# A change to a kernel

A Trainium2 kernel in Tile. Each change is traced through the code before it is run; then its result is given, and at the end why.

## The inputs

From the reference program:

~~~python
kernel_name = 'mk_decoder_postln_d1_seqx_r2_0d2d95'
~~~

The reference program's inputs, by name, type and shape:

~~~text
x: float32 [8, 512, 512]
ctx_1024: float32 [8, 512, 512]
mask_BxS2_bf1: bool [8, 512]
L0_attn_ln_w: float32 [512]
L0_attn_ln_b: float32 [512]
L0_attn_in_proj_w: float32 [512, 2048]
L0_attn_conv_w: float32 [1024, 4]
L0_attn_conv_b: float32 [1024]
L0_attn_x_proj_w: float32 [1024, 64]
L0_attn_dt_proj_w: float32 [32, 1024]
L0_attn_dt_proj_b: float32 [1024]
L0_attn_A_log: float32 [1024, 16]
L0_attn_D_param: float32 [1024]
L0_attn_out_proj_w: float32 [1024, 512]
L0_attn_res_scale: float32 [1]
L0_xattn_Wq: float32 [512, 512]
L0_xattn_bq: float32 [512]
L0_xattn_Wk: float32 [512, 512]
L0_xattn_bk: float32 [512]
L0_xattn_Wv: float32 [512, 512]
L0_xattn_bv: float32 [512]
L0_xattn_Wo: float32 [512, 512]
L0_xattn_bo: float32 [512]
L0_ffn_wg: float32 [32, 512]
L0_ffn_w1: float32 [32, 512, 512]
L0_ffn_w2: float32 [32, 512, 512]
L0_ffn_w3: float32 [32, 512, 512]
L0_ffn_sw1: float32 [512, 512]
L0_ffn_sw2: float32 [512, 512]
L0_ffn_sw3: float32 [512, 512]
~~~

## The kernel

This version passes the check below. Parts that the changes do not touch are left out, as marked.

~~~python
from contextlib import ExitStack
import concourse.bass as bass
import concourse.tile as tile
from concourse import mybir
from concourse.masks import make_identity
F32 = mybir.dt.float32
I32 = mybir.dt.int32
U8 = mybir.dt.uint8
AF = mybir.ActivationFunctionType
ALU = mybir.AluOpType
AX = mybir.AxisListType
PSUM = bass.MemoryType.PSUM
DRAM = bass.MemoryType.DRAM
P = 128
B, S, D = 8, 512, 512
DC = D // P
EPS = 1e-5
LN_EXP = "natural_log_exp_and_others"
DI = 1024
NST = 16
RANK = 32
CC = DI // P
T = 256
NT_ = T // P
NG = 4
HP = P // 2
NPB = 3
NH = 16
HD = 32
SC = S // P
E = 32
K = 4
G = 8
EG = E // G
LG = 4
N = B * S
CAP = int(1.25 * N * K / E)
SLOTS = E * CAP
CJ = CAP // P
HALF = CAP // 2
ROW = D + E + 1
def rsqrt(nc, pool, var, n, name):
    v = pool.tile([P, n], F32, tag=f"{name}v")
    nc.vector.tensor_scalar(v, var, EPS, None, ALU.add)
    r = pool.tile([P, n], F32, tag=f"{name}r")
    nc.scalar.activation(r, v, AF.Ln)
    nc.scalar.activation(r, r, AF.Exp, scale=-0.5)
    m = pool.tile([P, n], F32, tag=f"{name}m")
# ... lines 49 to 51 left out
    o = pool.tile([P, n], F32, tag=f"{name}o")
    nc.vector.tensor_tensor(o, r, m, ALU.mult)
    return o
def layernorm(nc, pool, tiles, outs, name):
    n = len(tiles)
    mv = pool.tile([P, n, 2], F32, tag=f"{name}mv")
    for j, t in enumerate(tiles):
        st = pool.tile([P, 6], F32, tag=f"{name}st")
        nc.vector.bn_stats(st, t)
        nc.vector.bn_aggr(mv[:, j, :], st)
    r = rsqrt(nc, pool, mv[:, :, 1], n, name)
    less = pool.tile([P, n], F32, tag=f"{name}less")
    nc.vector.scalar_tensor_tensor(less, mv[:, :, 0], -1.0, r, ALU.mult, ALU.mult)
    for j, (t, o) in enumerate(zip(tiles, outs)):
        nc.scalar.activation(o, t, AF.Identity, bias=less[:, j : j + 1], scale=r[:, j : j + 1])
def layers(ctx, tc, a, x1d, filld, based, xbuf):
    nc = tc.nc
    cp = ctx.enter_context(tc.tile_pool(name="l_const", bufs=1))
    sm = ctx.enter_context(tc.tile_pool(name="l_small", bufs=2))
    gm = ctx.enter_context(tc.tile_pool(name="l_gate", bufs=1))
    p1 = ctx.enter_context(tc.tile_pool(name="l_p1", bufs=1))
    p2 = ctx.enter_context(tc.tile_pool(name="l_p2", bufs=2))
    p3 = ctx.enter_context(tc.tile_pool(name="l_p3", bufs=2))
    bcp = ctx.enter_context(tc.tile_pool(name="l_bc", bufs=4))
    dp = ctx.enter_context(tc.tile_pool(name="l_dram", bufs=2, space=DRAM))
    psm = ctx.enter_context(tc.tile_pool(name="l_psm", bufs=2, space=PSUM))
    psy = ctx.enter_context(tc.tile_pool(name="l_psy", bufs=1, space=PSUM))
    pss = ctx.enter_context(tc.tile_pool(name="l_pss", bufs=2, space=PSUM))
    pso = ctx.enter_context(tc.tile_pool(name="l_pso", bufs=1, space=PSUM))
    ident = cp.tile([P, P], F32, name="l_ident")
    make_identity(nc, ident)
    twice = cp.tile([P, HP], F32, name="l_twice")
    nc.vector.tensor_tensor(twice, ident[:, 0:HP], ident[:, HP:P], ALU.add)
    def const(name, shape, src):
        t = cp.tile(shape, F32, name=f"l_{name}")
        nc.sync.dma_start(t, src)
        return t
    def rows(w):
        return w.rearrange("(c p) f -> p c f", p=P)
    lnw = const("lnw", [P, DC], a["ln_w"])
    lnb = const("lnb", [P, DC], a["ln_b"])
    cw = const("cw", [P, CC, 4], rows(a["conv_w"]))
# ... lines 94 to 97 left out
    dpar = const("dpar", [P, CC], a["D_param"])
    rs = const("rs", [P, 1], a["res_scale"].partition_broadcast(P))
    aneg = cp.tile([P, CC, 2, NST // NG, NG // 2], F32, name="l_aneg")
# ... lines 101 to 110 left out
    conv_tail = cp.tile([P, CC, 3], F32, name="l_conv_tail")
    state = cp.tile([P, CC, NST // NG, NG], F32, name="l_state")
    nothing = cp.tile([P, NG, 1], F32, name="l_nothing")
    nc.gpsimd.memset(nothing, 0.0)
    das = [cp.tile([P, NG, T + 1], F32, name=f"l_da{i}") for i in range(2)]
# ... lines 116 to 121 left out
    bo = const("bo", [P, D], a["bo"].partition_broadcast(P))
    wg = const("wg", [P, DC, E], rows(a["wg"]))
    ones = cp.tile([P, P], F32, name="l_ones")
    nc.gpsimd.memset(ones, 1.0)
    before = cp.tile([P, P], F32, name="l_before")
# ... lines 127 to 129 left out
    lower = cp.tile([P, G, G], F32, name="l_lower")
# ... lines 131 to 139 left out
    early = cp.tile([P, SC, E], F32, name="l_early")
# ... lines 141 to 143 left out
    first = cp.tile([P, SC, E], F32, name="l_first")
    nc.gpsimd.iota(
        first, pattern=[[0, SC], [CAP, E]], base=-SLOTS, channel_multiplier=0, allow_small_or_imprecise_dtypes=True
    )
    taken = cp.tile([P, SC + 1, E], F32, name="l_taken")
    nc.gpsimd.memset(taken, 0.0)
    qas, kas = [], []
    for i in range(NPB):
        qas.append(cp.tile([P, S], F32, name=f"l_qa{i}"))
        kas.append(cp.tile([P, S], F32, name=f"l_ka{i}"))
# ... lines 154 to 156 left out
    va = cp.tile([P, SC, NH // 2, 3 * HD], F32, name="l_va")
    nc.gpsimd.memset(va[:, :, :, HD : 2 * HD], 1.0)
    mu8 = p3.tile([P, D], F32, tag="row", name="mu8").bitcast(U8)[0:B, 0:S]
    nc.sync.dma_start(mu8, a["mask"])
    fl = p3.tile([P, D], F32, tag="row", name="fl")
    nc.vector.tensor_copy(fl[0:B, :], mu8)
    nc.vector.tensor_scalar(fl[0:B, :], fl[0:B, :], -1.0, 1e8, ALU.add, ALU.mult)
    nc.sync.dma_start(filld, fl[0:B, :])
    def big(tag, name):
        return p1.tile([P, SC * (ROW if tag == "s1" else D)], F32, tag=tag, name=name)
    def quad(tag, name):
        return big(tag, name)[:, 0 : DC * S].rearrange("p (c t) -> p c t", c=DC)
    zero = big("s3", "zero")[:, 0:ROW]
    nc.gpsimd.memset(zero, 0.0)
    nc.gpsimd.iota(zero.bitcast(I32)[:, D + E :], pattern=[[0, 1]], base=N, channel_multiplier=1)
    nc.sync.dma_start(based[N : N + P, :], zero[:, 0:D])
    def clear(e):
        nc.sync.dma_start(
            xbuf[e * CAP : (e + 1) * CAP, :].rearrange("(j p) d -> p j d", p=P),
            zero.unsqueeze(1).to_broadcast([P, CJ, ROW]),
        )
    def pieces():
        w_in, w_out = rows(a["in_proj_w"]), rows(a["out_proj_w"])
        xs = [w_in[:, :, 2 * q * P : 2 * (q + 1) * P] for q in range(CC // 2)]
        zs = [w_in[:, :, DI + 2 * q * P : DI + 2 * (q + 1) * P] for q in range(CC // 2)]
        outs = [w_out[:, 2 * q : 2 * q + 2, :] for q in range(CC // 2)]
        n = B * (S // T)
        order = list(xs)
        for i in range(n):
            order += (outs if i else []) + zs + (xs if i + 1 < n else [])
        order += outs
        got = None
        for src in order + [None]:
            nxt = None
            if src is not None:
                nxt = p2.tile([P, 4 * 2 * P], F32, tag="wm", name="wm").rearrange(
                    "p (c f) -> p c f", c=src.shape[1]
                )
                nc.sync.dma_start(nxt, src)
            if got is not None:
                yield got
            got = nxt
    piece = pieces()
    def load_x(b, t, f):
        f["xt"] = xt = p1.tile([P, NT_, D], F32, tag="xt", name="xt")
        nc.sync.dma_start(xt, a["x"][b, t * T : (t + 1) * T, :].rearrange("(j p) d -> p j d", p=P))
    def norm_x(f):
        xt = f["xt"]
        xs = [xt[:, j, :] for j in range(NT_)]
        layernorm(nc, sm, xs, xs, "ln1")
    def flip_x(q, f):
        if q == 0:
            f["xnT"], f["xs"] = p1.tile([P, DC, T], F32, tag="xnT", name="xnT"), {}
        xn, xnT = f["xt"], f["xnT"]
        ps = psm.tile([P, 2, T], F32, tag="mm", name="ps_t")
        for i in range(2):
            dc = 2 * q + i
            for j in range(NT_):
                nc.tensor.transpose(ps[:, i, j * P : (j + 1) * P], xn[:, j, dc * P : (dc + 1) * P], ident)
        def scaled():
            for i in range(2):
                dc = 2 * q + i
                nc.scalar.activation(
                    xnT[:, dc, :], ps[:, i, :], AF.Identity, bias=lnb[:, dc : dc + 1], scale=lnw[:, dc : dc + 1]
                )
        return scaled
    def project(f, name):
        w = next(piece)
        ps = psm.tile([P, 2, T], F32, tag="mm", name=name)
        for i in range(2):
            for dc in range(DC):
                nc.tensor.matmul(
                    ps[:, i, :],
                    w[:, dc, i * P : (i + 1) * P],
                    f["xnT"][:, dc, :],
                    start=(dc == 0),
                    stop=(dc == DC - 1),
                )
        return ps
    def convolve(t, q, f):
        c0 = 2 * q
        ps = project(f, "ps_x")
        def first_tap():
            xp = p1.tile([P, 2, T + 3], F32, tag="xp", name="xp")
            if t == 0:
                nc.gpsimd.memset(xp[:, :, 0:3], 0.0)
            else:
                nc.gpsimd.tensor_copy(xp[:, :, 0:3], conv_tail[:, c0 : c0 + 2, :])
            nc.scalar.copy(xp[:, :, 3:], ps)
            if t < S // T - 1:
                nc.gpsimd.tensor_copy(conv_tail[:, c0 : c0 + 2, :], xp[:, :, T : T + 3])
            f["xs"][q] = xs = p2.tile([P, 2, T], F32, tag="xs", name="xs", bufs=6)
            for i in range(2):
                c = c0 + i
                nc.scalar.activation(
                    xs[:, i, :], xp[:, i, 0:T], AF.Identity, bias=cb[:, c : c + 1], scale=cw[:, c, 0:1]
                )
            def other_taps():
                for i in range(2):
                    acc = xs[:, i, :]
                    for k in range(1, 4):
                        nc.vector.scalar_tensor_tensor(
                            acc, xp[:, i, k : k + T], cw[:, c0 + i, k : k + 1], acc, ALU.mult, ALU.add
                        )
            return other_taps
        return first_tap
    def gate_x(q, f):
        if q == 0:
            f["zs"] = p1.tile([P, CC, T], F32, tag="zs", name="zs")
        ps = project(f, "ps_z")
        return lambda: nc.scalar.copy(f["zs"][:, 2 * q : 2 * q + 2, :], ps) and None
    def silu(*tiles):
        for v in tiles:
            tc.keep_in_program_order(nc.scalar.activation(v, v, AF.Silu))
        tc.keep_in_program_order(nc.scalar.preload_act_table_set(LN_EXP))
    def x_proj(f):
        psd = psm.tile([P, 2, T], F32, tag="mm", name="ps_d")
        for c in range(CC):
            nc.tensor.matmul(
                psd[0:64, 0, :], w_x[:, c, :], f["xs"][c // 2][:, c % 2, :], start=(c == 0), stop=(c == CC - 1)
            )
        def spill():
            f["xd"] = xd = p1.tile([64, T], F32, tag="xd", name="xd")
            nc.scalar.copy(xd, psd[0:64, 0, :])
            f["scr"] = scr = dp.tile([2 * NST, T], F32, tag="scr", name="scr")
            nc.sync.dma_start(scr, xd[RANK : RANK + 2 * NST, :])
        return spill
    def bcast(f, g):
        got = []
        for r0 in (g * NG, NST + g * NG):
            t = bcp.tile([P, NG // 2, T], F32, tag="bc", name="bc")
            for r in range(2):
                n0 = r0 + r * NG // 2
                nc.sync.dma_start(
                    t[r * HP : (r + 1) * HP], f["scr"][n0 : n0 + NG // 2, :].partition_broadcast(HP)
                )
            got.append(t.unsqueeze(1).to_broadcast([P, 2, NG // 2, T]))
        return got
    def prepare(q, f):
        ps = psm.tile([P, 2, T], F32, tag="mm", name="ps_dt")
        for i in range(2):
            c = 2 * q + i
            nc.tensor.matmul(
                ps[:, i, :], w_dt[:, c * P : (c + 1) * P], f["xd"][0:RANK, :], start=True, stop=True
            )
        def exponentials():
            u = p1.tile([P, 2, T], F32, tag="u", name="u")
            dt = p1.tile([P, 2, T], F32, tag="dt", name="dt")
            for i in range(2):
                c = 2 * q + i
                nc.scalar.activation(u[:, i, :], ps[:, i, :], AF.Abs, bias=b_dt[:, c : c + 1])
                nc.scalar.activation(dt[:, i, :], ps[:, i, :], AF.Relu, bias=b_dt[:, c : c + 1])
            nc.scalar.activation(u, u, AF.Exp, scale=-1.0)
            l = p1.tile([P, 2, T], F32, tag="l", name="l")
            nc.scalar.activation(l, u, AF.Ln, bias=1.0)
            w = dtx = p1.tile([P, 2, T], F32, tag="dtx", name="dtx")
            nc.scalar.activation(w, u, AF.Identity, bias=1.0)
            def both():
                nc.vector.scalar_tensor_tensor(w, w, -1.0, u, ALU.add, ALU.subtract)
                nc.vector.tensor_tensor(l, l, w, ALU.subtract)
                nc.vector.tensor_tensor(dt, dt, l, ALU.add)
                nc.vector.tensor_tensor(dtx, dt, f["xs"][q], ALU.mult)
                for i in range(2):
                    c = 2 * q + i
                    nc.scalar.activation(
                        f["xs"][q][:, i, :], f["xs"][q][:, i, :], AF.Identity, scale=dpar[:, c : c + 1]
                    )
                f["ready", q] = []
                for src in (dt, dtx):
                    to = p2.tile([P, 2, 2, T], F32, tag=f"both{len(f['ready', q])}", name="both")
                    for r in range(2):
                        for j in range(2):
                            nc.sync.dma_start(to[r * HP : (r + 1) * HP, :, j, :], src[j * HP : (j + 1) * HP])
                    f["ready", q].append(to)
            return both
        return exponentials
    def decays(c, g, dt, da):
        for n in range(NG):
            j, m = n // 2, n % 2
            nc.scalar.activation(da[:, n, 1:], dt[:, c % 2, j, :], AF.Exp, scale=aneg[:, c, j, g, m : m + 1])
    def carry(t, c, g):
        last = state[:, c, g].unsqueeze(2)
        h = p3.tile([P, NG, T + 1], F32, tag="h", name="h", bufs=4)
        nc.scalar.copy(h[:, :, 0:1], last if t else nothing)
        return h
    def scan(t, c, g, dtx, bc, da, h):
        steps = h.rearrange("p (j m) t -> p j m t", j=2)[:, :, :, 1:]
        nc.vector.tensor_tensor(
            steps, dtx[:, c % 2].unsqueeze(2).to_broadcast([P, 2, NG // 2, T]), bc[0], ALU.mult
        )
        flat = h.rearrange("p n t -> p (n t)")
        nc.vector.tensor_tensor_scan(flat, da.rearrange("p n t -> p (n t)"), flat, 0.0, ALU.mult, ALU.add)
        if t < S // T - 1:
            nc.vector.tensor_copy(state[:, c, g].unsqueeze(2), h[:, :, T : T + 1])
    def collect(c, g, h, bc, py, f):
        if g == 0:
            for j in range(2):
                nc.tensor.matmul(
                    py[j * HP : (j + 1) * HP, c % 2, :],
                    ident[:, j * HP : (j + 1) * HP],
                    f["xs"][c // 2][:, c % 2, :],
                    start=(c % 2 == 0),
                    stop=False,
                )
        steps = h.rearrange("p (j m) t -> p j m t", j=2)[:, :, :, 1:]
        nc.vector.tensor_tensor(steps, steps, bc[1], ALU.mult)
        for m in range(NG // 2):
            for j in range(2):
                s = (g, m, c % 2)
                nc.tensor.matmul(
                    py[j * HP : (j + 1) * HP, c % 2, :],
                    twice,
                    h[:, j * 2 + m, 1:],
# ... lines 370 to 372 left out
    def gated(q, f, py):
        f["xs"].pop(q)
        pair = f["zs"][:, 2 * q : 2 * q + 2, :]
        nc.vector.tensor_tensor(pair, pair, py, ALU.mult)
    def twice_x(b, t, f):
        f["o"] = o = p1.tile([P, NT_, D], F32, tag="xt", name="o")
        nc.sync.dma_start(o, a["x"][b, t * T : (t + 1) * T, :].rearrange("(j p) d -> p j d", p=P))
        nc.scalar.mul(o, o, 2.0)
    def back(half, b, t, f):
        if half == 0:
            f["po"] = [psm.tile([P, D], F32, tag="mm", name="po") for j in range(NT_)]
        yg, o, pos = f["zs"], f["o"], f["po"]
        for q in range(half * CC // 4, (half + 1) * CC // 4):
            w = next(piece)
            for j in range(NT_):
                for i in range(2):
                    c = 2 * q + i
                    nc.tensor.matmul(
                        pos[j], yg[:, c, j * P : (j + 1) * P], w[:, i, :], start=(c == 0), stop=(c == CC - 1)
                    )
        if half == 0:
            return
        def norm():
            outs = [o[:, j, :] for j in range(NT_)]
            for j in range(NT_):
                nc.vector.scalar_tensor_tensor(outs[j], pos[j], rs, outs[j], ALU.mult, ALU.add)
            layernorm(nc, sm, outs, outs, "ln2")
            r0 = b * S + t * T
            nc.sync.dma_start(x1d[r0 : r0 + T, :].rearrange("(j p) d -> p j d", p=P), o)
        return norm
    loaded = {}
    def load(name):
        loaded[name] = w = p2.tile([P, DC, D], F32, tag="wa", name="wa")
        nc.sync.dma_start(w, rows(a[name]))
    def new(shape, name):
        return gm.tile([P, SC, *shape], F32, tag=name, name=name)
    def wide(t, shape):
        return t.to_broadcast([P, SC, *shape])
    def pick(b, x2t, x2T, st):
        pl = psm.tile([P, SC, E], F32, tag="mm", name="ps_l")
        for j in range(SC):
            for dc in range(DC):
                nc.tensor.matmul(
                    pl[:, j, :], x2T[:, dc, j * P : (j + 1) * P], wg[:, dc, :], start=(dc == 0), stop=(dc == DC - 1)
                )
        return lambda: choose(b, x2t, pl, st)
    def choose(b, x2t, pl, st):
        m1 = new([1], "g_m1")
        nc.vector.tensor_reduce(m1, pl, AX.X, ALU.max)
        sc = new([E], "g_sc")
        nc.vector.tensor_tensor(sc, pl, wide(m1, [E]), ALU.subtract)
        nc.scalar.activation(sc, sc, AF.Exp)
        nc.vector.tensor_reduce(m1, sc, AX.X, ALU.add)
        nc.vector.reciprocal(m1, m1)
        nc.vector.tensor_tensor(sc, sc, wide(m1, [E]), ALU.mult)
        gs = new([G], "g_gs")
        nc.vector.tensor_reduce(gs.unsqueeze(3), sc.rearrange("p j (g e) -> p j g e", g=G), AX.X, ALU.max)
        rank = new([G], "g_rank")
        square = [P, SC, G, G]
        other = gs.unsqueeze(2).to_broadcast(square)
        own = gs.unsqueeze(3).to_broadcast(square)
        eq = gm.tile(square, F32, tag="g_eq", name="g_eq")
        nc.vector.tensor_tensor(eq, other, own, ALU.is_equal)
        nc.vector.tensor_tensor(eq, eq, lower.unsqueeze(1).to_broadcast(square), ALU.mult)
        gt = gm.tile(square, F32, tag="g_gt", name="g_gt")
        nc.vector.tensor_tensor(gt, other, own, ALU.is_gt)
        nc.vector.tensor_tensor(gt, gt, eq, ALU.add)
        nc.vector.tensor_reduce(rank.unsqueeze(3), gt, AX.X, ALU.add)
        nc.vector.tensor_scalar(rank, rank, float(LG), None, ALU.is_lt)
        kept = rank.unsqueeze(3).to_broadcast([P, SC, G, EG])
        work = new([E], "g_work")
        w4 = work.rearrange("p j (g e) -> p j g e", g=G)
        nc.vector.tensor_tensor(w4, sc.rearrange("p j (g e) -> p j g e", g=G), kept, ALU.mult)
        nc.vector.tensor_scalar(rank, rank, -1.0, None, ALU.add)
        nc.vector.tensor_tensor(w4, w4, kept, ALU.add)
        picked = []
        w = new([K], "g_w")
        for k in range(K):
            nc.vector.tensor_reduce(w[:, :, k : k + 1], work, AX.X, ALU.max)
            oh = gm.tile([P, SC, E], F32, tag=f"g_oh{k}", name="g_oh")
            nc.vector.tensor_tensor(
                oh, work, wide(w[:, :, k : k + 1], [E]), ALU.is_equal
            )
            nc.vector.tensor_tensor(oh, oh, early, ALU.mult)
            m2 = new([1], "g_m2")
            nc.vector.tensor_reduce(m2, oh, AX.X, ALU.max)
# ... lines 459 to 476 left out
    def place(picked, any_, st):
        flat = any_.rearrange("p j e -> p (j e)")
        pbn = psm.tile([P, 2, SC * E], F32, tag="mm", name="ps_b")
        pb, pn = pbn[:, 0, :], pbn[:, 1, :]
        nc.tensor.matmul(pb, before, flat, start=True, stop=True)
        nc.tensor.matmul(pn, ones, flat, start=True, stop=True)
        return lambda: locate(picked, pb, pn, st)
    def locate(picked, pb, pn, st):
        for j in range(SC):
            nc.vector.tensor_tensor(taken[:, j + 1, :], taken[:, j, :], pn[:, j * E : (j + 1) * E], ALU.add)
        pos = new([E], "g_sc")
# ... lines 488 to 499 left out
        st["dest"] = dest = gm.tile([P, SC, K], I32, tag="g_dest", name="dest")
        nc.vector.tensor_scalar(dest, ds_, float(SLOTS), None, ALU.add)
    def send(j, st):
        for k in range(K):
            put = nc.gpsimd.indirect_dma_start(
                out=xbuf,
                out_offset=bass.IndirectOffsetOnAxis(ap=st["dest"][:, j, k : k + 1], axis=0),
                in_=st["x2t"][:, j, :],
                in_offset=None,
                bounds_check=SLOTS - 1,
                oob_is_err=False,
            )
            tc.declare_no_dep(put.ins, group="slots", reason="other slots")
            tc.add_to_no_dep_group("slots", put.ins)
    def units(b):
        st = {}
        todo = []
        def unit(weight):
            return lambda fn: todo.append((weight, fn, False))
        @unit(0)
        def _():
            load("Wv")
            st["cT"] = cT = quad("s2", "cT")
            nc.sync.dma_start(cT, rows(a["ctx"][b]))
            st["mk"] = mk = p1.tile([P, S], U8, tag="mk", name="mk")
            nc.sync.dma_start(mk, a["mask"][b : b + 1, :].to_broadcast([P, S]))
            st["x1T"] = quad("s1", "x1T")
        def fetch(j):
            st["xr", j] = xr = p2.tile([P, D], F32, tag="xr", name="xr")
            nc.sync.dma_start(xr, x1d[b * S + j * P : b * S + (j + 1) * P, :])
        def flip(j):
            xr = st.pop(("xr", j))
            if j + 1 < SC:
                fetch(j + 1)
            ps = psm.tile([P, DC, P], F32, tag="mm", name="ps_tr")
            for dc in range(DC):
                nc.tensor.transpose(ps[:, dc, :], xr[:, dc * P : (dc + 1) * P], ident)
            return lambda: nc.scalar.copy(st["x1T"][:, :, j * P : (j + 1) * P], ps) and None
        def dense(lhs, rhs):
            ps = psm.tile([P, S], F32, tag="mm", name="ps_p")
            for dc in range(DC):
                nc.tensor.matmul(ps, lhs(dc), rhs(dc), start=(dc == 0), stop=(dc == DC - 1))
            return ps
        def values(pc):
            if pc == 0:
                load("Wk")
            w, cT = loaded["Wv"], st["cT"]
            ps = dense(lambda dc: cT[:, dc, pc * P : (pc + 1) * P], lambda dc: w[:, dc, :])
            return lambda: nc.scalar.copy(
                va[:, pc].rearrange("p i (j d) -> p i j d", d=HD)[:, :, 0:3:2, :],
                ps.rearrange("p (i j d) -> p i j d", j=2, d=HD),
            ) and None
        def keys(oc):
            if oc == 0:
                load("Wq")
                st["kT"] = quad("s4", "kT")
            w, cT = loaded["Wk"], st["cT"]
            ps = dense(lambda dc: w[:, dc, oc * P : (oc + 1) * P], lambda dc: cT[:, dc, :])
            return lambda: nc.vector.scalar_tensor_tensor(
                st["kT"][:, oc, :], ps, bk[:, oc : oc + 1], st["mk"], ALU.add, ALU.mult
            ) and None
        def queries(oc):
            if oc == 0:
                load("Wo")
                st["qT"] = quad("s3", "qT")
            w, x1T = loaded["Wq"], st["x1T"]
            ps = dense(lambda dc: w[:, dc, oc * P : (oc + 1) * P], lambda dc: x1T[:, dc, :])
            return lambda: nc.scalar.activation(
                st["qT"][:, oc, :], ps, AF.Identity, bias=bq[:, oc : oc + 1], scale=HD**-0.5
            ) and None
        def spread(i):
            n = (b * NH // 2 + i) % NPB
            st[i] = qa, ka = qas[n], kas[n]
            for j in range(2):
                r0, r1 = (i % 2) * 2 * HD + j * HD, j * 2 * HD
                nc.sync.dma_start(qa[r1 : r1 + HD, :], st["qT"][r0 : r0 + HD, i // 2, :])
                nc.sync.dma_start(ka[r1 : r1 + HD, :], st["kT"][r0 : r0 + HD, i // 2, :])
                nc.sync.dma_start(ka[r1 + HD : r1 + HD + 1, :], filld[b : b + 1, :])
        def maximum(i, lt):
            qa, ka = st[i]
            if lt == 0:
                st["mx", i] = p2.tile([P, SC, 2], F32, tag="mx", name="mx")
            ps = pss.tile([P, 2, S], F32, tag="sc", name="ps_s")
            for j in range(2):
                r = slice(j * 2 * HD, j * 2 * HD + HD + 1)
                nc.tensor.matmul(ps[:, j, :], qa[r, lt * P : (lt + 1) * P], ka[r, :], start=True, stop=True)
            mx = st["mx", i]
            return lambda: nc.vector.tensor_reduce(mx[:, lt, :].unsqueeze(2), ps, AX.X, ALU.max) and None
        def negate(i):
            mx = st.pop(("mx", i))
            pm = psm.tile([P, S], F32, tag="mm", name="ps_m")
            for lt in range(SC):
                nc.tensor.transpose(pm[0:2, lt * P : (lt + 1) * P], mx[:, lt, :], ident)
            def put():
                nm = p3.tile([P, D], F32, tag="row", name="nm")
                nc.scalar.mul(nm[0:2, :], pm[0:2, :], -1.0)
                for j in range(2):
                    r0 = j * 2 * HD + HD + 1
                    nc.sync.dma_start(st[i][0][r0 : r0 + 1, :], nm[j : j + 1, :])
            return put
        def weigh(i, kc):
            qa, ka = st[i]
            ps = pss.tile([P, 2, S], F32, tag="sc", name="ps_t")
            for j in range(2):
                r = slice(j * 2 * HD, j * 2 * HD + HD + 2)
                nc.tensor.matmul(ps[:, j, :], ka[r, kc * P : (kc + 1) * P], qa[r, :], start=True, stop=True)
            def exponentials():
                st["eT", i, kc] = eT = p2.tile([P, 2, S], F32, tag="eT", name="eT")
                nc.scalar.activation(eT, ps, AF.Exp)
            return exponentials
        def gather(i, kc):
            if kc == 0:
                st["po"] = pso.tile([P, S], F32, tag="po", name="po")
# ... lines 613 to 625 left out
            def split():
                raw = p3.tile([P, D], F32, tag="row", name="raw")
                nc.scalar.copy(raw, po)
                if i % 2 == 0:
                    st["total"] = p1.tile([P, S], F32, tag="total", name="total")
                attT, total, oc = st["attT"], st["total"], i // 2
                for j in range(2):
                    r0, r1 = (0, HD) if j == 0 else (3 * HD, 2 * HD)
                    to = slice((i % 2) * 2 * HD + j * HD, (i % 2) * 2 * HD + (j + 1) * HD)
                    nc.sync.dma_start(attT[to, oc, :], raw[r0 : r0 + HD, :])
                    nc.sync.dma_start(total[to, :], raw[r1 : r1 + HD, :])
            return split
        def divide(oc):
            attT, total = st["attT"], st["total"]
            r = p3.tile([P, D], F32, tag="row", name="r")
            nc.scalar.activation(r, total, AF.Ln)
            nc.scalar.activation(r, r, AF.Exp, scale=-1.0)
            nc.vector.tensor_tensor(total, total, r, ALU.mult)
            nc.vector.scalar_tensor_tensor(total, total, -2.0, r, ALU.add, ALU.mult)
            nc.vector.scalar_tensor_tensor(
                attT[:, oc, :], attT[:, oc, :], -1.0, total, ALU.mult, ALU.mult
            )
        def output(lt):
            if lt == 0:
                st["x2t"] = big("s1", "x2t").rearrange("p (j r) -> p j r", j=SC)
                st["x2"] = [st["x2t"][:, j, 0:D] for j in range(SC)]
            xr = st.pop(("xr", lt))
            if lt + 1 < SC:
                fetch(lt + 1)
            w, attT = loaded["Wo"], st["attT"]
            pp = dense(lambda dc: attT[:, dc, lt * P : (lt + 1) * P], lambda dc: w[:, dc, :])
            def add_up():
                nc.vector.tensor_tensor(xr, pp, xr, ALU.add)
                nc.vector.tensor_tensor(st["x2"][lt], xr, bo, ALU.add)
                if lt == SC - 1:
                    layernorm(nc, sm, st["x2"], st["x2"], "ln3")
            return add_up
        def flip2(j):
            if j == 0:
                load("sw3")
                st["x2T"] = quad("s4", "x2T")
            ps = psm.tile([P, DC, P], F32, tag="mm", name="ps_tr")
            for dc in range(DC):
                nc.tensor.transpose(ps[:, dc, :], st["x2"][j][:, dc * P : (dc + 1) * P], ident)
            return lambda: nc.scalar.copy(st["x2T"][:, :, j * P : (j + 1) * P], ps) and None
        def hidden(name, ic):
            x2T = st["x2T"]
            if name == "sw1" and ic == 0:
                st["hT"] = quad("s3", "hT")
            if name == "sw3" and ic == 0:
                load("sw2")
            w, hT = loaded[name], st["hT"]
            ps = dense(lambda dc: w[:, dc, ic * P : (ic + 1) * P], lambda dc: x2T[:, dc, :])
            def use():
                if name == "sw3":
                    nc.vector.tensor_tensor(hT[:, ic, :], hT[:, ic, :], ps, ALU.mult)
                    return
                nc.scalar.copy(hT[:, ic, :], ps)
                if ic == DC - 1:
                    silu(hT)
            return use
        def shared(j):
            w, hT = loaded["sw2"], st["hT"]
            pz = dense(lambda dc: hT[:, dc, j * P : (j + 1) * P], lambda dc: w[:, dc, :])
            def out():
                z = p3.tile([P, D], F32, tag="row", name="z")
                nc.vector.tensor_tensor(z, pz, st["x2"][j], ALU.add)
                r0 = b * S + j * P
                nc.sync.dma_start(based[r0 : r0 + P, :], z)
            return out
        def add(weight, fn, *args, dry=False):
            todo.append((weight, lambda: fn(*args), dry))
        for j in range(SC):
            add(3.4, values, j)
        for j in range(DC):
            add(3.4, keys, j)
            if j == 2:
                add(0, fetch, 0)
        for j in range(SC):
            add(0.5, flip, j)
        for j in range(DC):
            add(3.4, queries, j, dry=(j == 0))
        add(0, spread, 0)
        add(0, spread, 1)
        pairs, ahead = NH // 2, SC + 2
        late = []
        def max_at(m):
            if late:
                add(0.4, negate, late.pop())
            if m < pairs * SC:
                add(0.9, maximum, m // SC, m % SC)
                if m % SC == SC - 1:
                    late.append(m // SC)
        for m in range(ahead):
            max_at(m)
        add(0, load, "sw1")
        for n in range(pairs * SC + 4):
            i, k = n // SC, n % SC
            if k == 0 and i + 2 < pairs:
                add(0, spread, i + 2)
            max_at(n + ahead)
            if i < pairs:
                add(0.9, weigh, i, k)
            if 0 < n <= pairs * SC:
                add(0.9, gather, (n - 1) // SC, (n - 1) % SC)
            if n > 3 and (n - 3) % (2 * SC) == 0:
                add(0, divide, (n - 3) // (2 * SC) - 1, dry=(n > pairs * SC))
        add(0, fetch, 0)
        for lt in range(SC):
            add(3.4, output, lt)
        for j in range(SC):
            add(0.5, flip2, j, dry=(j == 0))
        for ic in range(DC):
            add(3.4, hidden, "sw1", ic, dry=(ic == 0))
            if ic == 0:
                add(1.5, lambda: pick(b, st["x2t"], st["x2T"], st))
        for ic in range(DC):
            add(3.4, hidden, "sw3", ic)
            if ic == (2 if b == B - 1 else 3):
                add(0.5, lambda: place(*st["picked"], st))
        sends = [(0, send, j, st) for j in range(SC)]
        if b == B - 1:
            for part in sends:
                add(*part)
        for j in range(SC):
            add(3.4, shared, j, dry=(j == 0))
            if b < B - 1:
                add(*sends[j])
        return todo
    load("Wo")
    rep = p3.tile([P, D], F32, tag="row", name="rep")
    psb = psm.tile([P, D], F32, tag="mm", name="ps_bo")
    for dc in range(DC):
# ... lines 759 to 761 left out
        )
    nc.vector.tensor_tensor(bo, bo, psb, ALU.add)
    chunks = [(b, t) for b in range(B) for t in range(S // T)]
    steps = [(q, g, i) for q in range(CC // 2) for g in range(NST // NG) for i in range(2)]
    left = []
    def settle():
        got = [part() for part in left]
        left[:] = [x for x in got if x]
    def dry():
        while left:
            settle()
    def do(fn, *args, first=False):
        if first:
            dry()
        rest = fn(*args)
        settle()
        if rest:
            left.append(rest)
    def work(k):
        front = 6.9 if k in (1, 2) else 3.4 if 3 <= k < 7 or k in (12, 15, 18, 21, 24) else 1.0 if k in (11, 26) else 0.0
        return 1.2 + front
    f = {}
    load_x(0, 0, f)
    norm_x(f)
    for q in range(DC // 2):
        do(flip_x, q, f)
    for q in range(CC // 2):
        do(convolve, 0, q, f, first=(q == 0))
    dry()
    silu(*f["xs"].values())
    do(x_proj, f)
    dry()
    do(prepare, 0, f)
    dry()
    bc, n = bcast(f, 0), 0
    decays(0, 0, f["ready", 0][0], das[0])
    old, side = None, []
    for i, (b, t) in enumerate(chunks):
        nf = {}
        after = chunks[i + 1] if i + 1 < len(chunks) else None
        if t == 0 and b:
            side, spent = units(b - 1), 0.0
            own = [work(k) for k in range(len(steps))] * 2
            whole = sum(own) + sum(x[0] for x in side)
        py = None
        for k, (q, g, ci) in enumerate(steps):
            if ci == 0:
                if (q, g) != (CC // 2 - 1, NST // NG - 1):
                    bcn = bcast(f, (g + 1) % (NST // NG))
                else:
                    bcn = bcast(nf, 0) if after else None
            h = carry(t, 2 * q + ci, g)
            if k + 1 < len(steps) or after:
                nq, ng, ni = steps[(k + 1) % len(steps)]
                decays(2 * nq + ni, ng, (f if k + 1 < len(steps) else nf)["ready", nq][0], das[(n + 1) % 2])
            scan(t, 2 * q + ci, g, f["ready", q][1], bc, das[n % 2], h)
            n += 1
            if k % 8 == 0:
                if k:
                    gated(q - 1, f, py)
                elif old:
                    gated(CC // 2 - 1, old[2], old[3])
                py = psy.tile([P, 2, T], F32, tag="py", name="py")
            if k == 0 and old:
                twice_x(*old[:3])
            if k in (1, 2) and old:
                do(back, k - 1, *old[:3], first=True)
            if 3 <= k < 7:
                do(gate_x, k - 3, f, first=(k == 3))
            if k == 7:
                dry()
                silu(f["zs"])
            if k % 8 == 3:
                if q + 1 < CC // 2:
                    do(prepare, q + 1, f)
                elif after:
                    do(prepare, 0, nf)
            if after:
                if k == 5:
                    load_x(*after, nf)
                if k == 9:
                    norm_x(nf)
                if k == 11:
                    for j in range(DC // 2):
                        do(flip_x, j, nf)
                if k in (12, 15, 18, 21):
                    do(convolve, after[1], (k - 12) // 3, nf, first=(k == 12))
                if k == 23:
                    dry()
                    silu(*nf["xs"].values())
                if k == 24:
                    do(x_proj, nf)
            if side and (k >= 3 or t and k == 0):
                at = t * len(steps) + k + 1
                while side and spent + sum(own[:at]) <= whole * at / len(own):
                    w, fn, alone = side.pop(0)
                    spent += w
                    do(fn, first=alone)
            settle()
            collect(2 * q + ci, g, h, bc, py, f)
            if ci == 1:
                bc = bcn
            if i < 2 and k % 2:
                clear(i * E // 2 + k // 2)
        while t and side:
            _, fn, alone = side.pop(0)
            do(fn, first=alone)
        old = (b, t, f, py)
        f = nf
    gated(CC // 2 - 1, old[2], old[3])
    twice_x(*old[:3])
    for j in range(2):
        do(back, j, *old[:3], first=True)
    dry()
    for _, fn, alone in units(B - 1):
        do(fn, first=alone)
    dry()
def experts(ctx, tc, a, xbuf, based):
    nc = tc.nc
    cp = ctx.enter_context(tc.tile_pool(name="e_const", bufs=1))
    wp = ctx.enter_context(tc.tile_pool(name="e_w", bufs=2))
    p2 = ctx.enter_context(tc.tile_pool(name="e_p2", bufs=2))
    psh = ctx.enter_context(tc.tile_pool(name="e_psh", bufs=4, space=PSUM))
    pst = ctx.enter_context(tc.tile_pool(name="e_pst", bufs=2, space=PSUM))
    pso = ctx.enter_context(tc.tile_pool(name="e_pso", bufs=2, space=PSUM))
    ident = cp.tile([P, P], F32, name="e_ident")
    make_identity(nc, ident)
    def load(e):
        got = []
        xe = p2.tile([P, CJ, ROW], F32, tag="xe", name="xe")
        nc.sync.dma_start(xe, xbuf[e * CAP : (e + 1) * CAP, :].rearrange("(j p) d -> p j d", p=P))
        got.append(xe)
        for n in ("w1", "w3", "w2"):
            w = wp.tile([P, DC, D], F32, tag=n, name=n)
            nc.sync.dma_start(w, a[n][e].rearrange("(c p) f -> p c f", p=P))
            got.append(w)
        return got
    nxt = load(0)
    for e in range(E):
        xe, w1, w3, w2 = nxt
        nxt = load(e + 1) if e + 1 < E else None
        xT = p2.tile([P, DC, CAP], F32, tag="xT", name="xT")
        for j in range(CJ):
            ps = pst.tile([P, D], F32, tag="tr", name="ps_t")
# ... lines 906 to 908 left out
        hT = p2.tile([P, DC, CAP], F32, tag="hT", name="hT")
        for ic in range(DC):
            for hf in range(2):
                cols = slice(hf * HALF, (hf + 1) * HALF)
                p_1 = psh.tile([P, HALF], F32, tag="h", name="ps_h1")
# ... lines 914 to 917 left out
                p_3 = psh.tile([P, HALF], F32, tag="h", name="ps_h3")
# ... lines 919 to 924 left out
        for j in range(CJ):
            po = pso.tile([P, D], F32, tag="po", name="po")
# ... lines 927 to 930 left out
            y = p2.tile([P, D], F32, tag="y", name="y", bufs=2 * CJ)
# ... lines 932 to 940 left out
def finish(ctx, tc, based, out):
    nc = tc.nc
    sm = ctx.enter_context(tc.tile_pool(name="c_small", bufs=4))
    pp = ctx.enter_context(tc.tile_pool(name="c_p", bufs=4))
    tc.keep_in_program_order(nc.scalar.preload_act_table_set(LN_EXP))
    for i in range(B):
        rows = slice(i * S, (i + 1) * S)
        acc = pp.tile([P, SC, D], F32, tag="acc", name="acc")
        nc.sync.dma_start(acc, based[rows, :].rearrange("(j p) d -> p j d", p=P))
        o = pp.tile([P, SC, D], F32, tag="o", name="o")
        layernorm(nc, sm, [acc[:, j, :] for j in range(SC)], [o[:, j, :] for j in range(SC)], "ln4")
        nc.scalar.dma_start(out[rows, :].rearrange("(j p) d -> p j d", p=P), o)
def program(tc, a, out):
    nc = tc.nc
    with tc.tile_pool(name="dram", bufs=1, space=DRAM) as dram:
        x1d = dram.tile([N, D], F32, name="x1d")
        filld = dram.tile([B, S], F32, name="filld")
        based = dram.tile([N + P, D], F32, name="based")
        xbuf = dram.tile([SLOTS, ROW], F32, name="xbuf")
        nc.scalar.preload_act_table_set(LN_EXP)
        with ExitStack() as ctx:
            layers(ctx, tc, a, x1d, filld, based, xbuf)
        with ExitStack() as ctx:
            experts(ctx, tc, a, xbuf, based)
        with ExitStack() as ctx:
            finish(ctx, tc, based, out)
def kernel(**inputs):
# ... lines 968 to 971 left out
    def cols(v):
        return v.reshape(-1, P).T
# ... lines 974 to 981 left out
    for name, v in inputs.items():
# ... lines 983 to 985 left out
        args[short] = nc.dram_tensor(f"in_{short}", v.shape, mybir.dt.from_np(v.dtype), kind="ExternalInput").ap()
    out = nc.dram_tensor("out", (N, D), F32, kind="ExternalOutput").ap()
# ... lines 988 to 992 left out
~~~

## The check

Each version is built for the chip and then run in the instruction-level simulator with its race detector on. The run must end, and the outputs must be finite and agree with the reference within bounds. A version can fail by a data race, a semaphore race, a deadlock, NaN or inf, wrong values, a read of memory that it has not written, or a refusal by the build. The simulator fills memory that was never written with NaN and refuses most reads of bytes that still belong to an earlier tile. Tile gives a tile its slot at its first write; tiles of one tag take their slots in the order in which the code first writes them, while other ready work may be reordered; a deadlock over slots is found when the kernel is built. The race detector takes semaphore waits and drains, with what follows from them, as order. Queue order serves between TensorE's matmuls and transposes, except in the row-tile case below; on another engine it does not order a compute instruction's write after an earlier compute instruction's read, whatever the distance. It also counts as data races, when nothing orders them, two engines on one PSUM bank and 32-partition quadrant, reads included; two matmuls from different row tiles of one tiling mode into one bank and quadrant; and two Pool instructions in which different Q7 cores both read or both write the same 16 partitions, the cores being counted from each operand's start partition. A wait on an engine's compute instruction covers its earlier compute instructions. Most reads of SBUF or PSUM bytes last written under another tensor's name are refused, padding included.

## Change 1, to the kernel above

~~~diff
--- before.py
+++ after.py
@@ -175,6 +175,11 @@
             xbuf[e * CAP : (e + 1) * CAP, :].rearrange("(j p) d -> p j d", p=P),
             zero.unsqueeze(1).to_broadcast([P, CJ, ROW]),
         )
+    def add_to(out, in_):
+        nc.gpsimd.dma_start(out=out, in_=in_, accum_op=ALU.add)
+    def one_more(out, in_, then):
+        add_to(out, in_)
+        return then
     def pieces():
         w_in, w_out = rows(a["in_proj_w"]), rows(a["out_proj_w"])
         xs = [w_in[:, :, 2 * q * P : 2 * (q + 1) * P] for q in range(CC // 2)]
@@ -238,27 +243,24 @@
         ps = project(f, "ps_x")
         def first_tap():
             xp = p1.tile([P, 2, T + 3], F32, tag="xp", name="xp")
-            if t == 0:
-                nc.gpsimd.memset(xp[:, :, 0:3], 0.0)
-            else:
-                nc.gpsimd.tensor_copy(xp[:, :, 0:3], conv_tail[:, c0 : c0 + 2, :])
+            nc.scalar.copy(xp[:, :, 0:3], conv_tail[:, c0 : c0 + 2, :] if t else nothing[:, 0:2, :].to_broadcast([P, 2, 3]))
             nc.scalar.copy(xp[:, :, 3:], ps)
             if t < S // T - 1:
-                nc.gpsimd.tensor_copy(conv_tail[:, c0 : c0 + 2, :], xp[:, :, T : T + 3])
+                nc.scalar.copy(conv_tail[:, c0 : c0 + 2, :], xp[:, :, T : T + 3])
             f["xs"][q] = xs = p2.tile([P, 2, T], F32, tag="xs", name="xs", bufs=6)
             for i in range(2):
                 c = c0 + i
                 nc.scalar.activation(
                     xs[:, i, :], xp[:, i, 0:T], AF.Identity, bias=cb[:, c : c + 1], scale=cw[:, c, 0:1]
                 )
-            def other_taps():
-                for i in range(2):
-                    acc = xs[:, i, :]
-                    for k in range(1, 4):
-                        nc.vector.scalar_tensor_tensor(
-                            acc, xp[:, i, k : k + T], cw[:, c0 + i, k : k + 1], acc, ALU.mult, ALU.add
-                        )
-            return other_taps
+            return lambda: tap(1, xp, xs)
+        def tap(k, xp, xs):
+            more = p2.tile([P, 2, T], F32, tag="tap", name="tap")
+            for i in range(2):
+                nc.scalar.mul(more[:, i, :], xp[:, i, k : k + T], cw[:, c0 + i, k : k + 1])
+            add_to(xs, more)
+            if k < 3:
+                return lambda: tap(k + 1, xp, xs)
         return first_tap
     def gate_x(q, f):
         if q == 0:
@@ -309,26 +311,25 @@
             nc.scalar.activation(u, u, AF.Exp, scale=-1.0)
             l = p1.tile([P, 2, T], F32, tag="l", name="l")
             nc.scalar.activation(l, u, AF.Ln, bias=1.0)
-            w = dtx = p1.tile([P, 2, T], F32, tag="dtx", name="dtx")
+            w = p1.tile([P, 2, T], F32, tag="w", name="w")
             nc.scalar.activation(w, u, AF.Identity, bias=1.0)
-            def both():
-                nc.vector.scalar_tensor_tensor(w, w, -1.0, u, ALU.add, ALU.subtract)
-                nc.vector.tensor_tensor(l, l, w, ALU.subtract)
-                nc.vector.tensor_tensor(dt, dt, l, ALU.add)
-                nc.vector.tensor_tensor(dtx, dt, f["xs"][q], ALU.mult)
-                for i in range(2):
-                    c = 2 * q + i
-                    nc.scalar.activation(
-                        f["xs"][q][:, i, :], f["xs"][q][:, i, :], AF.Identity, scale=dpar[:, c : c + 1]
-                    )
-                f["ready", q] = []
-                for src in (dt, dtx):
-                    to = p2.tile([P, 2, 2, T], F32, tag=f"both{len(f['ready', q])}", name="both")
-                    for r in range(2):
-                        for j in range(2):
-                            nc.sync.dma_start(to[r * HP : (r + 1) * HP, :, j, :], src[j * HP : (j + 1) * HP])
-                    f["ready", q].append(to)
-            return both
+            nc.scalar.activation(w, w, AF.Identity, scale=-1.0, bias=1.0)
+            add_to(w, u)
+            return lambda: one_more(w, l, lambda: one_more(w, dt, lambda: both(w, u)))
+        def both(dt, dtx):
+            nc.vector.tensor_tensor(dtx, dt, f["xs"][q], ALU.mult)
+            for i in range(2):
+                c = 2 * q + i
+                nc.scalar.activation(
+                    f["xs"][q][:, i, :], f["xs"][q][:, i, :], AF.Identity, scale=dpar[:, c : c + 1]
+                )
+            f["ready", q] = []
+            for src in (dt, dtx):
+                to = p2.tile([P, 2, 2, T], F32, tag=f"both{len(f['ready', q])}", name="both")
+                for r in range(2):
+                    for j in range(2):
+                        nc.sync.dma_start(to[r * HP : (r + 1) * HP, :, j, :], src[j * HP : (j + 1) * HP])
+                f["ready", q].append(to)
         return exponentials
     def decays(c, g, dt, da):
         for n in range(NG):
@@ -374,12 +375,9 @@
         f["xs"].pop(q)
         pair = f["zs"][:, 2 * q : 2 * q + 2, :]
         nc.vector.tensor_tensor(pair, pair, py, ALU.mult)
-    def twice_x(b, t, f):
-        f["o"] = o = p1.tile([P, NT_, D], F32, tag="xt", name="o")
-        nc.sync.dma_start(o, a["x"][b, t * T : (t + 1) * T, :].rearrange("(j p) d -> p j d", p=P))
-        nc.scalar.mul(o, o, 2.0)
     def back(half, b, t, f):
         if half == 0:
+            f["o"] = p1.tile([P, NT_, D], F32, tag="xt", name="o")
             f["po"] = [psm.tile([P, D], F32, tag="mm", name="po") for j in range(NT_)]
         yg, o, pos = f["zs"], f["o"], f["po"]
         for q in range(half * CC // 4, (half + 1) * CC // 4):
@@ -392,14 +390,18 @@
                     )
         if half == 0:
             return
+        x = a["x"][b, t * T : (t + 1) * T, :].rearrange("(j p) d -> p j d", p=P)
+        def scaled():
+            for j in range(NT_):
+                nc.scalar.mul(o[:, j, :], pos[j], rs)
+            add_to(o, x)
+            return lambda: one_more(o, x, norm)
         def norm():
             outs = [o[:, j, :] for j in range(NT_)]
-            for j in range(NT_):
-                nc.vector.scalar_tensor_tensor(outs[j], pos[j], rs, outs[j], ALU.mult, ALU.add)
             layernorm(nc, sm, outs, outs, "ln2")
             r0 = b * S + t * T
             nc.sync.dma_start(x1d[r0 : r0 + T, :].rearrange("(j p) d -> p j d", p=P), o)
-        return norm
+        return scaled
     loaded = {}
     def load(name):
         loaded[name] = w = p2.tile([P, DC, D], F32, tag="wa", name="wa")
@@ -524,9 +526,11 @@
             st["mk"] = mk = p1.tile([P, S], U8, tag="mk", name="mk")
             nc.sync.dma_start(mk, a["mask"][b : b + 1, :].to_broadcast([P, S]))
             st["x1T"] = quad("s1", "x1T")
-        def fetch(j):
+        def fetch(j, more=None):
             st["xr", j] = xr = p2.tile([P, D], F32, tag="xr", name="xr")
             nc.sync.dma_start(xr, x1d[b * S + j * P : b * S + (j + 1) * P, :])
+            if more is not None:
+                add_to(xr, more)
         def flip(j):
             xr = st.pop(("xr", j))
             if j + 1 < SC:
@@ -651,12 +655,11 @@
                 st["x2"] = [st["x2t"][:, j, 0:D] for j in range(SC)]
             xr = st.pop(("xr", lt))
             if lt + 1 < SC:
-                fetch(lt + 1)
+                fetch(lt + 1, bo)
             w, attT = loaded["Wo"], st["attT"]
             pp = dense(lambda dc: attT[:, dc, lt * P : (lt + 1) * P], lambda dc: w[:, dc, :])
             def add_up():
-                nc.vector.tensor_tensor(xr, pp, xr, ALU.add)
-                nc.vector.tensor_tensor(st["x2"][lt], xr, bo, ALU.add)
+                nc.vector.tensor_tensor(st["x2"][lt], pp, xr, ALU.add)
                 if lt == SC - 1:
                     layernorm(nc, sm, st["x2"], st["x2"], "ln3")
             return add_up
@@ -730,7 +733,7 @@
                 add(0.9, gather, (n - 1) // SC, (n - 1) % SC)
             if n > 3 and (n - 3) % (2 * SC) == 0:
                 add(0, divide, (n - 3) // (2 * SC) - 1, dry=(n > pairs * SC))
-        add(0, fetch, 0)
+        add(0, fetch, 0, bo)
         for lt in range(SC):
             add(3.4, output, lt)
         for j in range(SC):
@@ -778,7 +781,7 @@
         if rest:
             left.append(rest)
     def work(k):
-        front = 6.9 if k in (1, 2) else 3.4 if 3 <= k < 7 or k in (12, 15, 18, 21, 24) else 1.0 if k in (11, 26) else 0.0
+        front = 6.9 if k in (1, 2) else 3.4 if 3 <= k < 7 or k in (10, 13, 16, 19, 24) else 1.0 if k % 8 in (1, 3) else 0.0
         return 1.2 + front
     f = {}
     load_x(0, 0, f)
@@ -822,8 +825,6 @@
                 elif old:
                     gated(CC // 2 - 1, old[2], old[3])
                 py = psy.tile([P, 2, T], F32, tag="py", name="py")
-            if k == 0 and old:
-                twice_x(*old[:3])
             if k in (1, 2) and old:
                 do(back, k - 1, *old[:3], first=True)
             if 3 <= k < 7:
@@ -839,13 +840,13 @@
             if after:
                 if k == 5:
                     load_x(*after, nf)
+                if k == 7:
+                    norm_x(nf)
                 if k == 9:
-                    norm_x(nf)
-                if k == 11:
                     for j in range(DC // 2):
                         do(flip_x, j, nf)
-                if k in (12, 15, 18, 21):
-                    do(convolve, after[1], (k - 12) // 3, nf, first=(k == 12))
+                if k in (10, 13, 16, 19):
+                    do(convolve, after[1], (k - 10) // 3, nf, first=(k == 10))
                 if k == 23:
                     dry()
                     silu(*nf["xs"].values())
@@ -869,7 +870,6 @@
         old = (b, t, f, py)
         f = nf
     gated(CC // 2 - 1, old[2], old[3])
-    twice_x(*old[:3])
     for j in range(2):
         do(back, j, *old[:3], first=True)
     dry()
~~~

### Trace

1. Hunks in order.
- `add_to`, `one_more`: GpSimd DMA with `accum_op=ALU.add`.
- `convolve`: halo and `conv_tail` copies move from GpSimd to ScalarE; taps 1 to 3 become `scalar.mul` into new tag `tap` (`p2`, [P,2,T], bufs 2) plus `add_to(xs, more)`, one tap per `settle`.
- `prepare`: new tag `w` in `p1`, tag `dtx` gone; three accumulates into `w`; `both(w, u)` writes the product into `u`; PSUM `ps_dt` readers unchanged.
- `twice_x` removed; `o` (tag `xt`) is created in `back` half 0 and first written in `scaled`; two `add_to(o, x)`.
- `fetch` gains `more`; `output` and `add(0, fetch, 0, bo)` pass `bo`; one VectorE add removed.
- `work` weights; `norm_x` k=7, `flip_x` k=9, `convolve` k=10, 13, 16, 19.

2. Legality. The Trainium skill, "DMA: Bandwidth & Descriptors", states that accumulation during a DMA is issued from GpSimd only, that DMA cannot reach PSUM, and warns that an accumulating DMA beside another access of the same bytes loses writes. All destinations (`xs`, `w`, `o`, `xr`) are fp32 SBUF tiles; sources are SBUF or DRAM `x`. The new DMAs carry no `declare_no_dep`, so Tile tracks them as writers of their tiles. `nc.scalar.mul(o[:, j, :], pos[j], rs)` reads PSUM on ScalarE with a [P,1] scale, a legal pairing.

3. Space. `p1`: `dtx` (2×256×4 = 2048 B) out, `w` (2048 B) in. `p2`: `tap` adds 2×2048 = 4096 B per partition. Some constants are in left-out lines, so the total cannot be formed.

4. Is tag `xt` (`p1`, bufs=1) written in a workable order? Old code: `twice_x` wrote `o` at k=0, then `load_x` wrote the next `xt` at k=5. New trace for chunk i≥1:
- k=1: `do(back, 0, ..., first=True)`: tile call only, no write.
- k=2: `do(back, 1, first=True)` returns `scaled`; `do` runs its `settle()` before `left.append(rest)`. The step's own `settle()` then runs `scaled`: first write of `o`, first `add_to(o, x)`; left holds the `one_more` lambda.
- k=3: `do(gate_x, 0, f, first=True)` calls `dry()`: second `add_to`, then `norm` with `ln2` and the store to `x1d`.
- k=5: `load_x` writes the next `xt`.
The previous `xt` holder was last read by the `flip_x` transposes at k=9 of the earlier chunk. Order xt, o, xt is kept, and `o` is fully traced two steps before the next tile needs the slot.

5. PSUM tag `mm` (2 slots). Both `po` tiles hold the slots from k=1 until `scaled` at k=2; `ps_z` comes at k=3. Can a side unit take `mm` between? Side units run only when `k >= 3 or t and k == 0`. A closure left from k=0 is drained by the `first=True` at k=1. At k=9: `do(flip_x,0)` leaves scaled0; `do(flip_x,1)` writes the second slot, its settle runs scaled0, the next settle runs scaled1. At k=19 `prepare(3, f)` and `convolve(3)` fall in the same step: `prepare` writes `ps_dt` and leaves `exponentials`; `convolve` writes `ps_x`, and its settle runs `exponentials`, the reader of `ps_dt`. If a side unit runs next, its settle runs `first_tap`. Every `mm` reader is the first closure, so longer chains do not hold a bank.

6. Does `both` run before `f["ready", nq]` is read? `prepare` at k=3 (also 11, 19, 27). Counting only the step settles: `exponentials` k=3, `one_more(w,l)` k=4, `one_more(w,dt)` k=5, `both` k=6. `decays` reads `f["ready", q+1]` at the start of k=7. For `prepare(0, nf)` at k=27: `both` at k=30 at the latest, read at k=31. In the prologue `dry()` follows `do(prepare, 0, f)`. One step of margin in the worst case.

7. Tags `u`, `dt`, `l`, `w` have one slot each. Their readers, including the `both0`/`both1` DMAs, are traced by k=6; the next `prepare` writes at k=11. `both(w, u)` overwrites `u`, which `add_to(w, u)` read; that DMA precedes two more accumulates on `w`, and the VectorE multiply reads `w`, so it follows all three.

8. Values in `prepare`. Old: w=(1+u)−1−u, l−=w, dt+=l. New: w=1+u; w=1−w; +u gives −((1+u)−1−u); +l; +dt. Result dt+l−old w, same quantity. `both` binds dt=`w`, dtx=`u`, and `q`, `f` come from `prepare`'s scope. `both` returns None, ending the chain. `back`: rs·pos + x + x equals the old 2x + rs·pos up to rounding.

9. Convolution and `xp` (`p1`, one slot). Prologue: do(0) leaves ft0; do(1) runs ft0, leaves [tap1(0), ft1]. do(2) runs tap1(0), then ft1, which first-writes xp(1) while tap2(0) and tap3(0), readers of xp(0), are not yet traced. do(3) runs [tap2(0), tap1(1), ft2]; `dry` runs [tap3(0), tap2(1), tap1(2), ft3], and so on. In the old code `other_taps` of q ran before ft(q+1) in the same settle, so this overlap is new.

10. Is that a cycle? xp(1) gets the slot only after tap3(0) has read xp(0). Tile can reorder ready work, so tap2(0) can run ahead of ft1. Tag `tap`, however, is first written in code order: T1 tap1(0), T2 tap2(0), T3 tap1(1), T4 tap3(0), T5 tap2(1). T3's first write is `nc.scalar.mul(more[:, i, :], xp[:, i, k : k + T], ...)` on xp(1). xp(1) waits for the release of xp(0), which waits for the mul into T4, which must be first-written after T3. T3 needs xp(1); xp(1) needs T4; T4 follows T3. The cycle is closed whatever the slot count of `tap`, and lies in the prologue.

11. Steady state for comparison: convolve at k=10 gives ft at k=10, taps at k=11 or earlier, tap3 by the settle inside `do` at k=13, before the next ft is appended. At k=19 ft3 runs in that step, tap3 by k=22, with `dry()` at k=23. The three-step spacing covers the chain there; the prologue `for q in range(CC // 2): do(convolve, 0, q, f, first=(q == 0))` has no such spacing.

12. Remaining places. `nothing[:, 0:2, :]` is memset at set-up; `conv_tail` is written at t=0 before the read at t=1, both on ScalarE under Tile's tracking. `bo` is finished by `tensor_tensor(bo, bo, psb, ...)` before any unit runs; `fetch` calls for `flip` pass no `more`, so `x1T` is unchanged. `xr` has 2 slots: xr(lt+1) is written in `output(lt)`, while `add_up(lt−1)`, reader of the tile two back, is traced just after and needs nothing from the new tile. `choose`, `collect`, `experts`, `gather`, `kernel`, `locate`, `rsqrt` are partly left out and not relied on.

13. Weighing. Values, legality and the steady-state schedule hold. The 4096 B of `tap` might exceed SBUF, which is possible but cannot be shown. The prologue cycle among xp(0), xp(1) and `tap` tiles T3 and T4 follows from printed lines on every schedule, and should be found as a slot deadlock at build time.

Verdict before the run: it deadlocks (chance of passing: 6 in 100).

### Result

The version was refused by the build.

~~~text
ValueError: Not enough space for pool "l_bc" with 8 kb per partition, max_allocated=0 in MemoryType.SB. There was 4.53125 kb per partition left
  Pool allocated at kernel.py:75
  line 989, in kernel: program(tc, args, out)
  line 961, in program: with ExitStack() as ctx:
~~~

## Trying a fix

The message says that pool `l_bc` needs 8 kb per partition and finds 4.53125 kb. Its four `bc` slots of 2 × 256 × 4 = 2048 B are unchanged. The line that sets the fault off is the new `more = p2.tile([P, 2, T], F32, tag="tap", name="tap")`: two slots, 4 kb, in a pool opened earlier. Without it 8.53125 kb remain, since `w` merely replaces `dtx`. A single `tap` slot would leave 6.53125 kb, still too little, so the taps need existing space. Tag `row` has two 2048 B slots whose tiles are written and used up within one closure. Behind this refusal stands the prologue cycle over `xp` and the tap tiles, steps 9 and 10: each convolution's chain must be traced out before the next writes `xp`.

~~~diff
--- before.py
+++ after.py
@@ -256,5 +256,5 @@
             return lambda: tap(1, xp, xs)
         def tap(k, xp, xs):
-            more = p2.tile([P, 2, T], F32, tag="tap", name="tap")
+            more = p3.tile([P, 2, T], F32, tag="row", name="tap")
             for i in range(2):
                 nc.scalar.mul(more[:, i, :], xp[:, i, k : k + T], cw[:, c0 + i, k : k + 1])
@@ -790,5 +790,5 @@
         do(flip_x, q, f)
     for q in range(CC // 2):
-        do(convolve, 0, q, f, first=(q == 0))
+        do(convolve, 0, q, f, first=True)
     dry()
     silu(*f["xs"].values())
~~~

The SBUF total returns to that of the passing kernel, with 0.53125 kb to spare after `l_bc`. In the prologue `dry()` now traces all three taps before the next `xp` is written; in the main loop the three-step spacing already does. Sharing `row` orders taps with `nm`, `raw`, `r` and `z`, but each is fully used before the next is written. The remaining risk is a fault in the accumulating DMAs that the build had not reached. Chance of passing: 80 in 100.

The patched version produced NaN or inf.

~~~text
NonfiniteError: ps_m_3151 has 256 nan elements, 25%
~~~

### A second try, on top of the first

The space fault is gone; a second one, hidden by it, shows. Of the 2 × 512 elements of `pm[0:2, :]` 256 are NaN: one `lt` block for both heads. `do` calls `fn` before `settle()`, so if `maximum(0, 3)` and `negate(0)` meet within one step, the transposes of `mx` are traced before the `tensor_reduce` that fills block 3. They are due once 45.5 and 46.4 of side weight fit. The old weights allow 45.59 at k=18, between the two, and the step's `settle()` parts them. The changed `front` line allows 45.375 at k=18 and 46.5 at k=19: both run in one step. The closing `units(B - 1)` loop also calls them back to back. A repair can drain before `negate`, whatever the weights; undoing the weights would leave it to chance.

~~~diff
--- before.py
+++ after.py
@@ -715,5 +715,5 @@
         def max_at(m):
             if late:
-                add(0.4, negate, late.pop())
+                add(0.4, negate, late.pop(), dry=True)
             if m < pairs * SC:
                 add(0.9, maximum, m // SC, m % SC)
~~~

With `dry=True`, `do` empties `left` before the transposes are traced, so all four blocks of `mx` are written first in both callers. Draining only brings closures forward that need earlier work alone, and adds no tile. The other units that read a closure's product have a drain or another unit between. What remains is a numerical or race fault in the accumulating DMAs later in the run, which this run may not have reached. Chance of passing: 85 in 100.

The patched version passed the check.

The run confirms that the space total and the slot order are accepted at build, and that the NaN is gone; the patched version was not run on a chip. The patch cures both faults. `dry=True` also drains before the seven later `negate` calls, where another unit already lay between, and the taps in `row` share slots with `nm`, `raw`, `r` and `z`. No run tested `first=True` alone, so the prologue cycle stays a reading of the code.

## Why change 1 failed

Two rules decide the case. All SBUF pools of `layers` share one partition's space, and `l_bc` is named because the pools opened before it leave less than the 8 kb that it needs, though it is unchanged. The kernel before the change had 544 B spare after it.

The second rule is that Tile's dependencies follow the order in which the code traces instructions. A reader traced before its writer does not wait for it; unless the simulator refuses the read, it reads what the memory held. `do` calls a unit's function first and settles the earlier closures afterwards, so a unit that reads what the closure of the unit just before it writes needs a step's `settle()`, a drain or another unit between them. Before the change only the pacing by `work` gave `maximum(0, 3)` and `negate(0)` that `settle()` in the main loop; nothing in the list of units required it. The closing `units(B - 1)` loop called the two back to back in the kernel before the change as well, and the check did not report it there. In the main loop the first `mx` tile meets memory that may never have been written, which the simulator fills with NaN.

On a chip. The build refuses this version, so no program exists and nothing reaches a chip.

The trace in hindsight. Step 3 counted the 4096 B correctly, then stopped: "Some constants are in left-out lines, so the total cannot be formed." A lower bound could be formed. Printed shapes give about 62 KiB for `p1`, 68 for `p2`, 20 for `p3`, 8 for `l_bc`, 5.4 for `gm` and 39.5 for `cp`, about 203 KiB. The printed uses of `w_x[:, c, :]` (8 × 64 columns) and `w_dt[:, c * P : (c + 1) * P]` (1024 columns) add 2 and 4 KiB if fp32, as the printed constants likely imply. That makes about 209 KiB, above the roughly 208 KiB that the Trainium skill, "SBUF — State Buffer", gives as usable on trn2.

Step 13 was therefore false in "possible but cannot be shown", and ranked the cycle first on that basis. The cycle of steps 9 and 10 follows from the printed lines, but no run reached it before the patched version drained it.

Step 13 was also false in "the steady-state schedule hold". Step 1 listed the `work` weights, yet no step asked which side units they now bring into one step, and step 12 did not look at `negate`.

To carry over. When a change adds a pool tag (tile bytes × `bufs`) to a kernel with many large SBUF pools, sum the printed tags into a lower bound, sizing unprinted tiles from their uses, and compare it with the usable 208 KiB or so before ranking a slot deadlock first. When it changes pacing weights, check each pair of adjacent units in which the second reads what the first one's closure writes.
